# A change to a kernel

A Trainium2 kernel in raw Bass. Each change is traced through the code before it is run; then its result is given, and at the end why.

## The inputs

From the reference program:

~~~python
kernel_name = 'mk_sandwich_d1_jaxref_r8_dc7ed8'
~~~

The reference program's inputs, by name, type and shape:

~~~text
L0_attn_x: float32 [16, 256, 128]
L0_attn_Wq: float32 [8, 128, 16]
L0_attn_bq: float32 [8, 16]
L0_attn_Wk: float32 [8, 128, 16]
L0_attn_bk: float32 [8, 16]
L0_attn_Wv: float32 [8, 128, 16]
L0_attn_bv: float32 [8, 16]
L0_attn_Wc2q: float32 [8, 16, 8]
L0_attn_bc2q: float32 [8, 8]
L0_attn_Wo: float32 [128, 128]
L0_attn_bo: float32 [128]
L0_attn_g1: float32 [128]
L0_attn_beta1: float32 [128]
L0_attn_g2: float32 [128]
L0_attn_beta2: float32 [128]
L0_attn_W1: float32 [128, 512]
L0_attn_b1: float32 [512]
L0_attn_Wm: float32 [512, 8]
L0_attn_bm: float32 [8]
L0_attn_Wqo: float32 [8, 512]
L0_attn_bqo: float32 [512]
L0_attn_W2: float32 [512, 128]
L0_attn_b2: float32 [128]
L0_ffn_gate_w: float32 [128, 8]
L0_ffn_w1: float32 [8, 128, 512]
L0_ffn_b1: float32 [8, 512]
L0_ffn_w2: float32 [8, 512, 128]
L0_ffn_b2: float32 [8, 128]
~~~

## The kernel

This version passes the check below. Parts that the changes do not touch are left out, as marked.

~~~python
from contextlib import ExitStack
import concourse.bass as bass
from concourse import mybir
F32 = mybir.dt.float32
BF16 = mybir.dt.bfloat16
FP16 = mybir.dt.float16
I32 = mybir.dt.int32
ALU = mybir.AluOpType
ACT = mybir.ActivationFunctionType
AX_X = mybir.AxisListType.X
AX_XY = mybir.AxisListType.XY
RMAX = bass.bass_isa.ReduceOp.max
P = 128
PI = 3.141592653589793
LN_EPS = 1e-05
# ... lines 16 to 25 left out
):
    NB, S, C = x_d.shape
    H, _, HD = Wq.shape
    NQ = Wc2q.shape[2]
    FF = W1.shape[1]
    NE, _, EF = ew1.shape
    assert C == P and H * HD == P and S == 2 * P and FF == 4 * P and EF == 4 * P
    TPB = S // P
    NT = NB * TPB
    GT = 4
    NG = NT // GT
    NH = 2
    GH = NG // NH
    TH = NT // NH
    NX = NE + 2
# ... lines 41 to 44 left out
    UW = 2 * TPB * S
    VW = HD + 1
# ... lines 47 to 50 left out
    XS = (NT * P - NE) // TS
    NS = XS + NE
    RB = NT * P // TS + 1
    NBLK = RB * NE // 2 + 1
    ROW = C + 5
    assert UW == 1024 and H * NQ * 2 == P
    ctx = ExitStack()
    with ctx:
        def sb(name, shape, dt=F32):
            return ctx.enter_context(nc.sbuf_tensor(name, shape, dt))
        def sem(name):
            return ctx.enter_context(nc.semaphore(name))
        ps = ctx.enter_context(nc.psum_tensor("ps", [P, 8, 512], F32))
        slot = [ps[:, 2 * i:2 * i + 2, :].rearrange("p a n -> p (a n)") for i in range(3)]
        tbank = ps[:, 6, :]
# ... lines 66 to 72 stand in the diff
        n_off = [0]
        def early(dt, *dims):
            n = 1
            for d in dims:
                n *= d
# ... lines 78 to 84 stand in the diff
            names = "abcd"[:len(dims)]
            return v.rearrange(f"p ({' '.join(names)}) -> p {' '.join(names)}", **dict(zip(names, dims)))
        big = sb("big", [P, 2, HP, UW])
        bigf = big[:, :, :, :].rearrange("p a u w -> p (a u w)")
        s_off = [0]
        def setup(*dims):
# ... lines 91 to 95 left out
            assert s_off[0] <= 8 * UW
# ... lines 97 to 105 left out
        rt = arena[:, 0:6 * NT * NE].rearrange("p (a t e) -> p a t e", a=6, t=NT)
        q_off = [6 * NT * NE]
        def late(n):
            v = arena[:, q_off[0]:q_off[0] + n]
            q_off[0] += n
# ... lines 111 to 116 stand in the diff
        assert q_off[0] <= 13 * 512
        mv_all = sb("mv_all", [P, 2, NT])
        zrow = sb("zrow", [P, ROW])
        u_bias = sb("u_bias", [P, P])
        n2 = sb("n2", [P, NT, 2 * H])
        inv = sb("inv", [P, NT, 2 * H])
        late_s = sb("late_s", [P, 2496])
        qm = late_s[:, 0:8 * TH * NQ].rearrange("p (h k t n) -> p h k t n", h=NH, k=4, t=TH)
        tl = late_s[:, 1024:1024 + 20 * NT].rearrange("p (k t) -> p k t", k=20)
        ex = late_s[:, 1664:1664 + NT * NX].rearrange("p (t n) -> p t n", t=NT)
        lx = late_s[:, 1984:1984 + 2 * NT * NE].rearrange("p (k t e) -> p k t e", k=2, t=NT)
        wuv, b_row, b_perm = (late_s[:, 256 * i:256 * i + 256].rearrange("p (a n) -> p a n", a=2) for i in range(3))
        b_row, b_perm = b_row[0:1], b_perm[0:1]
        vb = sb("vb", [P, NT, H * VW + 16])
        hT = sb("hT", [P, 512])
# ... lines 132 to 138 left out
        ident = sb("ident", [P, P])
# ... lines 140 to 148 left out
        xs_d = nc.dram_tensor("sorted_rows", [NBLK * TS, ROW], F32).ap()
# ... lines 150 to 154 left out
        vecs = sb("vecs", [P, NX])
        vecs_c = sb("vecs_c", [P, NX])
        wo_c = sb("wo_c", [P, C])
        be2c_bc = sb("be2c_bc", [P, C])
        M1 = sb("M1", [P, ZW])
        MB = sb("MB", [P, GT, ZW])
# ... lines 161 to 167 stand in the diff
        stats = sb("stats", [P, GT, 6])
        mv = sb("mv", [P, GT, 2])
        mhalf = sb("mhalf", [P, NT])
# ... lines 171 to 173 left out
        usq = [gb[:, 2 + i, :, :].rearrange("p t n -> p (t n)") for i in range(2)]
        zsq = gb[:, 0, :, :]
        gw_sb = vecs[:, 0:NE]
        tri = sb("tri", [P, P])
        ones = sb("ones", [P, P])
# ... lines 179 to 187 left out
        tri_m = sb("tri_m", [P, P])
        tok_id = sb("tok_id", [P, NT])
        rs = sb("rs", [P, 8, NT])
        sl_i = sb("sl_i", [P, NT], I32)
# ... lines 192 to 242 left out
        consts_ready = sem("consts_ready")
        zeros_ready = sem("zeros_ready")
        x_loaded = [sem(f"x_loaded{i}") for i in range(4)]
        xn_ready, xnT_ps, xnT_ready, uv_ps, u_out, v_out = (sem("p_" + n) for n in "xn xnT_ps xnT uv_ps u_out v_out".split())
        qk_ps, qk_out, qk_split = (sem("a_" + n) for n in "qk_ps qk_out qk_split".split())
        u_split = sem("a_u_split")
        m_split, turn_ps, turn_out = (sem("a_" + n) for n in "m_split turn_ps turn_out".split())
        qk_put, u_put, m_put, qk_in, u_in, m_in = ([sem(f"a_{n}{i}") for i in range(k)] for n, k in
                                                   (("qk_put", 2), ("u_put", 2), ("m_put", 2), ("qk_in", 3), ("u_in", 2), ("m_in", 2)))
        u_zero, stacks_set, wuv_ready, qkw_ready, flag_mins = (sem("a_" + n) for n in "u_zero stacks_set wuv qkw flag_mins".split())
# ... lines 253 to 279 left out
        h_rec = sem("h_rec")
        h_done = sem("h_done")
        zfill = sem("zfill")
# ... lines 283 to 289 stand in the diff
        f_rows = [sem(f"f_rows{i}") for i in range(DEPTH)]
        f_out = [sem(f"f_out{i}") for i in range(DEPTH)]
        fs = {n: sem("f_" + n) for n in (
            "bias xr xT_ps xT h_ps g y_ps yT y_tr wy st var r veps idx idxa nrm res").split()}
# ... lines 294 to 320 left out
        def T(k, h):
            return tl[:, k, h * TH:(h + 1) * TH]
        def rows(g, lo, hi):
            return srow[:, g * GT:(g + 1) * GT, lo:hi]
        def t_of(g):
            return u_sb[:, g * GT:(g + 1) * GT, :]
# ... lines 327 to 363 left out
        def _(sp):
# ... lines 365 to 383 left out
            sp.dma_start(gw_sb[:, :], gate_w).then_inc(post_loaded, 16)
# ... lines 385 to 434 left out
            def zeros(n):
                lo = z_at[0]
                z_at[0] += n
                sp.dma_start(zv[:, lo:lo + n, :], zrow[:, :].unsqueeze(1).to_broadcast([P, n, ROW])).then_inc(z_stored, 16)
# ... lines 439 to 478 left out
            sp.wait_ge(scat, 16 * NT)
# ... lines 480 to 482 left out
            sp.wait_ge(rsem["x"], 1)
# ... lines 484 to 500 left out
        def _(pool):
            nc.gpsimd.memset(bdiag[:, :], 0.0).then_inc(zeros_ready, 1)
            nc.gpsimd.memset(ident[:, :], 0.0).then_inc(consts_ready, 1)
            nc.gpsimd.memset(ident_b[:, :], 0.0).then_inc(consts_ready, 1)
            nc.gpsimd.memset(ident_h[:, :], 0.0).then_inc(consts_ready, 1)
            pool.wait_ge(consts_ready, 3)
            for m in (ident, ident_b, ident_h):
                nc.gpsimd.affine_select(out=m[:, :], in_=m[:, :], compare_op=ALU.not_equal, fill=1.0, base=0,
                                        pattern=[[-1, P]], channel_multiplier=1).then_inc(consts_ready, 1)
            nc.gpsimd.memset(mhalf[:, :], -0.5).then_inc(consts_ready, 1)
            nc.gpsimd.memset(one[:, :], 1.0).then_inc(consts_ready, 1)
            nc.gpsimd.memset(vb[:, :, 0:H * VW].rearrange("p t (h n) -> p t h n", h=H)[:, :, :, HD:VW], 1.0).then_inc(consts_ready, 1)
            nc.gpsimd.memset(vb[:, :, H * VW:H * VW + 16], 1.0).then_inc(consts_ready, 1)
            nc.gpsimd.memset(halfpi[:, :], PI / 2).then_inc(consts_ready, 1)
            nc.gpsimd.memset(e9[:, :], 0.0).then_inc(consts_ready, 1)
            nc.gpsimd.memset(wqoT[:, :, :], 0.0).then_inc(consts_ready, 1)
            nc.gpsimd.memset(mean_at[:, :, :], 0.0).then_inc(consts_ready, 1)
            nc.gpsimd.memset(wA_at[:, :, :], 0.0).then_inc(consts_ready, 1)
            nc.gpsimd.memset(gw_at[:, :, :], 0.0).then_inc(consts_ready, 1)
            nc.gpsimd.memset(MB[:, :, :], 0.0).then_inc(consts_ready, 1)
            nc.gpsimd.memset(ones[:, :], 1.0).then_inc(consts_ready, 1)
            pool.wait_ge(consts_ready, 18)
            nc.gpsimd.memset(mean_at.rearrange("p g n -> p (g n)")[:, 0:GH * 32:33], 1.0 / C).then_inc(consts_ready, 1)
            nc.gpsimd.memset(e9.rearrange("p (r n) -> p r n", n=32)[:, :, NQ:NQ + 1], 1.0).then_inc(consts_ready, 1)
            nc.gpsimd.affine_select(out=tri[:, :], in_=ones[:, :], compare_op=ALU.is_gt, fill=0.0, base=0,
                                    pattern=[[1, P]], channel_multiplier=-1).then_inc(consts_ready, 1)
            nc.gpsimd.iota(pref[:, :], pattern=[[-1, NE]], base=NE, channel_multiplier=0,
                           allow_small_or_imprecise_dtypes=True).then_inc(consts_ready, 1)
            nc.gpsimd.iota(extra_no[:, :], pattern=[[1, XS]], base=0, channel_multiplier=0,
                           allow_small_or_imprecise_dtypes=True).then_inc(consts_ready, 1)
            nc.gpsimd.iota(tok_id[:, :], pattern=[[S, NB], [1, TPB]], base=1, channel_multiplier=TPB,
                           allow_small_or_imprecise_dtypes=True).then_inc(consts_ready, 1)
            def pool_rstd(g):
                pool.wait_ge(st_var, g + 1)
                of_g = mv_all[:, 1, g * GT:(g + 1) * GT]
                nc.gpsimd.tensor_tensor(of_g, of_g, mhalf[:, 0:GT], ALU.pow).then_inc(st_rstd, 1)
            own_steps = [0]
            def chain(ins):
                own_steps[0] += 1
                ins.then_inc(pool_own, 1)
                pool.wait_ge(pool_own, own_steps[0])
# ... lines 542 to 555 left out
            def split_u(b):
# ... lines 557 to 563 left out
                by = inv[:, b * TPB:(b + 1) * TPB, :].rearrange("p t (a h) -> p (t a) h", a=2).unsqueeze(2).to_broadcast([P, 2 * TPB, NQ, H])
# ... lines 565 to 567 left out
            pool.wait_ge(consts_ready, 24)
# ... lines 569 to 574 left out
            pool_rstd(3)
            pool_rstd(4)
            split_qk(1)
            for g in range(5, NG):
# ... lines 579 to 585 stand in the diff
            nc.gpsimd.tensor_copy(be1_cols[:, :], cols[:, 2:3].to_broadcast([P, P])).then_inc(consts_ready, 1)
            nc.gpsimd.tensor_scalar(CE[:, 0:C], ident[:, :], -1.0 / C, None, ALU.add).then_inc(consts_ready, 1)
            pool.wait_ge(flag_all, 2)
# ... lines 589 to 597 left out
            def body(b, par, first, last, slow):
# ... lines 599 to 604 left out
                xb = x_all[:, b * TPB:(b + 1) * TPB, :]
                nc.gpsimd.tensor_tensor(xb, xb, mv_all[:, 0, b * TPB:(b + 1) * TPB].unsqueeze(2).to_broadcast([P, TPB, C]), ALU.subtract)
# ... lines 607 to 609 left out
            for h in range(NH):
                nc.gpsimd.memset(qe9[h][:, :, :], 0.0).then_inc(step["zero"], 1)
            nc.gpsimd.tensor_copy(srow[:, :, C + 1], tok_id[:, :]).then_inc(step["ids"], 1)
            for to, pattern, base in ((side, [[0, NE // 2], [-2, 2]], 1),
# ... lines 614 to 616 left out
                nc.gpsimd.iota(to[:, :], pattern=pattern, base=base, channel_multiplier=0,
                               allow_small_or_imprecise_dtypes=True).then_inc(step["ids"], 1)
            nc.gpsimd.iota(diag.rearrange("p a b -> p (a b)"), pattern=[[1, NE], [-1, NE]], base=0, channel_multiplier=0,
                           allow_small_or_imprecise_dtypes=True).then_inc(step["ids"], 1)
            nc.gpsimd.memset(seg[:, :], 1.0).then_inc(step["ids"], 1)
            nc.gpsimd.memset(seg_in[:, :, :], 0.0).then_inc(step["ids"], 1)
            nc.gpsimd.tensor_tensor(tri_m[:, :], tri[:, :], ones[:, :], ALU.subtract).then_inc(step["ids"], 1)
            pool.wait_ge(step["ids"], 9)
            nc.gpsimd.memset(seg.rearrange("p (e t) -> p e t", t=TH)[:, :, 0], 0.0).then_inc(step["ids"], 1)
            nc.gpsimd.tensor_copy(seg_in[:, :, 0], row_from[:, :]).then_inc(step["ids"], 1)
            def root(src, dst, made, done, n):
                pool.wait_ge(made, n)
                nc.gpsimd.tensor_tensor(dst, src, mhalf[:, 0:TH], ALU.pow).then_inc(done, 1)
            def std_y(h):
                root(T(0, h), T(1, h), step["va"], step["ra"], h + 1)
                pool.wait_ge(step["ra"], h + 1)
                pool.wait_ge(step["zero"], NH)
# ... lines 634 to 654 stand in the diff
                s = DEPTH * i + j
                par = j % 2
                pool.wait_ge(fs["var"], s + 1)
                apart(pool)
                nc.gpsimd.tensor_scalar(fst[:, par, :, 8], fst[:, par, :, 7], LN_EPS, None, ALU.add).then_inc(fs["veps"], 1)
                pool.wait_ge(fs["veps"], s + 1)
                nc.gpsimd.tensor_tensor(fst[:, par, :, 9], fst[:, par, :, 8], mhalf[:, 0:RS], ALU.pow).then_inc(fs["r"], 1)
            def f_store(i, j):
# ... lines 663 to 666 left out
                for t in range(RS):
                    nc.gpsimd.indirect_dma_start(out2, bass.IndirectOffsetOnAxis(ap=fidx[:, j, t:t + 1], axis=0),
                                                 fres[j][:, t, :], None, bounds_check=NT * P - 1,
# ... lines 670 to 678 left out
        def _(act):
# ... lines 680 to 687 left out
            nc.scalar.copy(wT[:, :, :].rearrange("p a n -> p (a n)"), ps[:, 4, 0:2 * P]).then_inc(set_cp, 1)
            def turn_x(g):
                act.wait_ge(xnT_ps, g + 1)
                nc.scalar.copy(xnT[:, g * GT * P:(g + 1) * GT * P], ps[:, 6 + g % 2, :]).then_inc(xnT_ready, 1)
            def take_v(g):
                act.wait_ge(u_out, g + 1)
                if g == 0:
                    act.wait_ge(consts_ready, 18)
                nc.scalar.copy(vb[:, g * GT:(g + 1) * GT, 0:H * VW].rearrange("p t (h n) -> p t h n", h=H)[:, :, :, 0:HD],
                               slot[g % 2].rearrange("p (t a h n) -> p a t h n", t=GT, a=2, h=H)[:, 1]).then_inc(v_out, 1)
            def squares(g):
                if g >= 2:
                    act.wait_ge(nrm_red, g - 1)
                nc.scalar.activation(usq[g % 2], u_sb[:, g * GT:(g + 1) * GT, :].rearrange("p t n -> p (t n)"), ACT.Square).then_inc(nrm_sq, 1)
# ... lines 702 to 710 left out
            def take_u(b):
# ... lines 712 to 714 left out
                nc.scalar.copy(u_turned[b % 2].rearrange("p j s -> p (j s)"), th[:, 0:2 * S]).then_inc(turn_out, 1)
            def take_max(b, r):
# ... lines 717 to 719 left out
                nc.scalar.copy(mrow[:, r, :], tb[0:H, 0:S]).then_inc(turn_out, 1)
# ... lines 721 to 727 left out
            for g in range(NG):
                if g + 2 < NG:
# ... lines 730 to 732 left out
                if g == 3:
                    roots(0)
            take_u(0)
# ... lines 736 to 742 stand in the diff
                    if slow:
                        act.wait_ge(g_f, b * HP + n + 1)
                        src = g_cos
# ... lines 746 to 752 left out
                    nc.scalar.activation(W[par][:, n, :], src, ACT.Sin, scale=PI * (1 - 1e-6)).then_inc(sin_ready, 1)
                def exp(b1, par1, n):
                    act.wait_ge(unit_free, unit_no["log", b1, n] + 1)
                    nc.scalar.activation(W[par1][:, n, :], W[par1][:, n, :], ACT.Exp).then_inc(p_ready, 1)
                def heads_out(b1):
                    act.wait_ge(pv_done, b1 + 2)
                    act.wait_ge(h_tr, b1 + 1)
                    nc.scalar.copy(hT[:, :], hbank).then_inc(h_sb, 1)
# ... lines 761 to 782 left out
            def turn(g):
# ... lines 784 to 786 left out
                nc.scalar.copy(aT[g % 2], ps[:, 0, :]).then_inc(step["aT"], 1)
            def take_acc(h):
                act.wait_ge(step["p1"], GH * (h + 1))
                if h:
                    act.wait_ge(step["acT"], h)
                nc.scalar.copy(acc_s, ps[0:64, 2 + h, :]).then_inc(step["acc"], 1)
            def square_y(g):
# ... lines 794 to 796 left out
                nc.scalar.activation(ysq[g % 2], xnT[:, g * GT * P:(g + 1) * GT * P], ACT.Square).then_inc(step["ysq"], 1)
# ... lines 798 to 800 left out
            def cos(h):
                act.wait_ge(step["ang"], h + 1)
                nc.scalar.activation(qm[:, h, 3, :, :], qm[:, h, 1, :, :], ACT.Sin, bias=halfpi[:, 0:1], scale=-2 * PI).then_inc(step["cos"], 1)
            def turn_qe(g):
# ... lines 805 to 807 left out
                nc.scalar.copy(qeT[g % 2], ps[:, g % 2, 0:P]).then_inc(step["qeT"], 1)
            def square_z(g):
# ... lines 810 to 812 left out
                for i in range(GT):
                    t = g * GT + i
                    sq = nc.scalar.activation(zsq[:, i, :], zregion(g, i)[:, 0:C], ACT.Square, scale=C ** -0.5, accum_out=tl[:, 8, t:t + 1])
                    if i % 2:
                        sq.then_inc(step["zsq"], 1)
            def square_t(g):
                act.wait_ge(step["t"], 2 * g + 2)
                if g:
                    act.wait_ge(step["tsq"], g)
                for i in range(GT):
# ... lines 823 to 832 stand in the diff
                sq.then_inc(step["sqx"], 1)
            def exps(h):
                act.wait_ge(rsem["e"], h + 1)
                d = rt[:, 1, h * TH:(h + 1) * TH, :]
                nc.scalar.activation(d, d, ACT.Exp).then_inc(rsem["s"], 1)
            turn(0)
            turn(1)
            for g in range(NG):
                if g == NG - 1:
                    tanh(0)
                square_y(g)
                if g + 2 < NG:
                    turn(g + 2)
                if g == GH - 1:
# ... lines 847 to 859 left out
            square_t(1)
            square_z(3)
            square_t(2)
# ... lines 863 to 882 stand in the diff
            def f_xr(i, j):
                s = DEPTH * i + j
                act.wait_ge(f_rows[j], 16 * (i + 1))
                if exists(*after(i, j, -2)):
                    act.wait_ge(fs["xT_ps"], s - 1)
                for t in range(RS):
                    xr = nc.scalar.activation(fxr[j % 2][:, t, :], frow[j][:, t, 0:C], ACT.Identity, bias=frow[j][:, t, C + 4:C + 5],
                                              scale=frow[j][:, t, C + 2:C + 3])
                xr.then_inc(fs["xr"], 1)
            def f_xT(i, j):
                act.wait_ge(fs["xT_ps"], DEPTH * i + j + 1)
                nc.scalar.copy(fxT[j % 2], ps[:, 0, 0:TS]).then_inc(fs["xT"], 1)
            def f_body(i, j):
# ... lines 896 to 909 left out
                nc.scalar.activation(fyT[par], ps[:, 5 + 2 * par, 0:TS], ACT.Identity, bias=bias).then_inc(fs["yT"], 1)
# ... lines 911 to 918 left out
        def _(pe):
            pe.sem_inc(pv_done, 1)
            pe.sem_inc(h_tr, 1)
            pe.wait_ge(consts_ready, 4)
# ... lines 923 to 934 left out
            pe.wait_ge(consts_ready, 8)
# ... lines 936 to 994 left out
            def weights_1():
                pe.wait_ge(post_loaded, 16 * 22)
                pe.wait_ge(consts_ready, 31)
# ... lines 998 to 1002 left out
            def weights_2():
                pe.wait_ge(w_dve, 1)
                for i in range(2, FC):
                    nc.tensor.transpose(hbank[:, (i - 2) * P:(i - 1) * P], w1_sb[:, i * P:(i + 1) * P], ident[:, :])
                nc.tensor.matmul(hbank[:, 256:256 + NX], CE[:, 0:C], vecs[:, :], start=True, stop=True).then_inc(w_pe, 1)
# ... lines 1008 to 1024 left out
            turn_x(1)
            pe.wait_ge(xnT_ready, 1)
            pe.wait_ge(wuv_ready, 2)
            make_qk(0, ps[:, 4, :])
# ... lines 1029 to 1035 stand in the diff
                if g + 2 < NG:
                    turn_x(g + 2)
                if g == GH:
                    pe.wait_ge(qk_out, 2)
                    pe.wait_ge(consts_ready, 28)
                if GH <= g < NG - 1:
                    gate_x(2 * (g - GH))
                    gate_x(2 * (g - GH) + 1)
            turn_u(0)
            turn_u(1)
            gate_x(NG - 2)
            gate_x(NG - 1).then_inc(step["xg"], 1)
            pe.wait_ge(v_out, NG)
            max_unit(0, 0)
# ... lines 1050 to 1056 stand in the diff
            max_unit(0, 3)
            turn_max(0, 0)
            def body(b, par, first, last, slow):
                i3 = b % 3
                def guard_unit(n):
# ... lines 1062 to 1065 left out
                    for h in range(2):
                        for kt in range(TPB):
                            c = (h * TPB + kt) * S
                            mm = nc.tensor.matmul(o[:, c:c + S], g_row[:, S + kt * P:S + (kt + 1) * P],
                                                  g_qrow[:, h * S:(h + 1) * S], start=True, stop=True)
                    mm.then_inc(g_ps, 1)
                    pe.wait_ge(g_min, HP * b + n + 1)
                def norm_rows():
                    pe.wait_ge(g_src, b + 1)
                    bank_free("m1", b)
                    for s in range(2):
                        for tt in range(TPB):
                            c = s * S + tt * P
                            mm = nc.tensor.transpose(tbank[0:H, c:c + P], g_norm[:, tt, s * H:(s + 1) * H], ident[:, :])
# ... lines 1080 to 1184 left out
            def of_y(g):
# ... lines 1186 to 1189 left out
                pe.wait_ge(step["ysq"], g + 1)
                nc.tensor.matmul(ps[32:64, 2 + g // GH, :], mean_at[:, g % GH, :], ysq[g % 2],
                                 start=first, stop=last, skip_group_check=True).then_inc(step["p1"], 1)
            def turn_acc(h):
                pe.wait_ge(step["acc"], h + 1)
                for i in range(GT):
                    mm = nc.tensor.transpose(ps[:, 2 + h, i * 64:(i + 1) * 64], acc_s[:, i * P:(i + 1) * P], ident[0:64, 0:64])
                mm.then_inc(step["acT"], 1)
            def turn_qe(g):
                pe.wait_ge(step["qe"], g // GH + 1)
                if g >= 2:
                    pe.wait_ge(step["qeT"], g - 1)
                flat = qe9[g // GH].rearrange("p t n -> p (t n)")
                c = (g % GH) * P
                nc.tensor.transpose(ps[:, g % 2, 0:P], flat[:, c:c + P], ident[:, :]).then_inc(step["qe_ps"], 1)
# ... lines 1205 to 1214 left out
            for g in range(NG + 1):
                if g + 1 < NG:
                    turn(g + 1)
                if g < NG:
                    out_proj(g)
                if g == GH + 1:
# ... lines 1221 to 1240 stand in the diff
                if exists(*after(i, j, -1)):
                    pe.wait_ge(fs["xT"], s)
                for t in range(RS):
                    mm = nc.tensor.transpose(ps[:, 0, t * P:(t + 1) * P], fxr[j % 2][:, t, :], ident[:, :])
# ... lines 1245 to 1284 left out
        def _(dve):
            own_steps = [0]
            def chain(ins):
                own_steps[0] += 1
                ins.then_inc(dve_own, 1)
                dve.wait_ge(dve_own, own_steps[0])
# ... lines 1291 to 1293 left out
            def ln_stats(g):
# ... lines 1295 to 1305 left out
                nc.vector.tensor_scalar(mv_all[:, 1, g * GT:(g + 1) * GT], mv[:, :, 1], LN_EPS, None, ALU.add).then_inc(st_var, 1)
# ... lines 1307 to 1316 left out
            def norm_out(g):
                dve.wait_ge(nrm_sq, g + 1)
                nc.vector.tensor_reduce(n2[:, g * GT:(g + 1) * GT, :].rearrange("p t h -> p (t h)"),
                                        usq[g % 2].rearrange("p (h n) -> p h n", n=NQ), AX_X, ALU.add).then_inc(nrm_red, 1)
            def take_u(g):
                dve.wait_ge(uv_ps, g + 1)
                nc.vector.tensor_tensor(u_sb[:, g * GT:(g + 1) * GT, :], slot[g % 2].rearrange("p (t a n) -> p t a n", t=GT, a=2)[:, :, 0, :],
                                        u_bias[:, :].unsqueeze(1).to_broadcast([P, GT, P]), ALU.add).then_inc(u_out, 1)
# ... lines 1325 to 1346 left out
            scale = [0.5 / HD ** 0.5, 1.0]
            for i in range(2):
                nc.vector.tensor_scalar(wqk[:, i, :].rearrange("p (d h) -> p h d", h=H), wraw[:, i, :].rearrange("p (h d) -> p h d", h=H),
                                        scale[i], None, ALU.mult)
                nc.vector.tensor_scalar(b_perm[:, i, :].rearrange("p (d h) -> p h d", h=H), b_row[:, i, :].rearrange("p (h d) -> p h d", h=H),
                                        scale[i], None, ALU.mult).then_inc(qkw_ready, 1)
# ... lines 1353 to 1407 left out
            def weights_2():
# ... lines 1409 to 1413 left out
                nc.vector.tensor_copy(be2_cols[:, :], vecs_c[:, NE:NE + 1].to_broadcast([P, P]))
                nc.vector.tensor_copy(w1T[:, 2:4, :].rearrange("p c n -> p (c n)"), hbank[:, 0:256]).then_inc(w_dve, 1)
            def weights_3():
# ... lines 1417 to 1422 left out
                nc.vector.tensor_scalar(bg_bc[:, NE:NE + 1], bg_bc[:, NE:NE + 1], 1.0 / C, LN_EPS, ALU.mult, ALU.add)
                nc.vector.tensor_scalar(M1[:, :], CE[:, :], cols[:, 0:1], None, ALU.mult).then_inc(set_cp, 1)
            def weights_4():
                dve.wait_ge(w_pe, 4)
                for g in range(GH):
# ... lines 1428 to 1431 left out
                    mb = nc.vector.tensor_copy(MB[r, i, :], hbank[r, 0:ZW])
                mb.then_inc(set_cp, 1)
            chain(nc.vector.reciprocal(std0[:, :], mv_all[:, 1, :]))
# ... lines 1435 to 1443 stand in the diff
            nc.vector.tensor_scalar(flag[:, :], small[:, 0:1], 1.001 * EPS_COS ** 2, None, ALU.is_lt).then_inc(flag_ready, 1)
            top(0, 2)
            top(0, 3)
            def body(b, par, first, last, slow):
# ... lines 1448 to 1463 left out
                def mask(n):
                    for h in range(2):
                        mk = nc.vector.tensor_scalar(g_qrow[:, h * S:(h + 1) * S], g_row[:, 0:S],
                                                     ident[0:H, 2 * n + h:2 * n + h + 1], None, ALU.mult)
# ... lines 1468 to 1475 left out
                def logits(n):
                    dve.wait_ge(unit_ready, unit_no["log", b, n] + 1)
                    nc.vector.scalar_tensor_tensor(W[par][:, n, :], W[par][:, n, :], 0.05, slot_of("log", b, n),
                                                   ALU.mult, ALU.add).then_inc(unit_free, 1)
# ... lines 1480 to 1522 left out
            def var_y(h):
                dve.wait_ge(step["acT"], h + 1)
                nc.vector.tensor_scalar(T(0, h).rearrange("p (g i) -> p g i", i=GT), turned(h, 32, 1)[:, :, :, 0], LN_EPS, None, ALU.add).then_inc(step["va"], 1)
            def angle(h):
# ... lines 1527 to 1530 left out
                nc.vector.tensor_tensor(q, q, bA_bc[:, :].unsqueeze(1).to_broadcast([P, TH, NQ]), ALU.add).then_inc(step["q8"], 1)
# ... lines 1532 to 1545 left out
            def weigh(g):
                for p in range(2):
                    t = g * GT + 2 * p
                    dve.wait_ge(step["zsq"], 2 * g + p + 1)
                    z = zview(g, 0, ZW)[:, p]
                    nc.vector.tensor_tensor(u_sb[:, t:t + 2, :], z[:, :, 0:C], g2_bc.unsqueeze(1).to_broadcast([P, 2, C]), ALU.mult)
                    nc.vector.tensor_copy(ex[:, t:t + 2, :], z[:, :, C:ZW]).then_inc(step["t"], 1)
            def var_z(h):
                dve.wait_ge(step["zsq"], NG * (h + 1))
                nc.vector.scalar_tensor_tensor(T(2, h), T(0, h), LN_EPS, T(8, h), ALU.mult, ALU.add).then_inc(step["vb"], 1)
            def var_o(h):
                mt, st = (ex[:, h * TH:(h + 1) * TH, i] for i in range(2))
                dve.wait_ge(step["t"], NG * (h + 1))
                chain(nc.vector.tensor_tensor(T(12, h), mt, mt, ALU.mult))
                dve.wait_ge(step["tsq"], GH * (h + 1))
                chain(nc.vector.tensor_tensor(T(13, h), T(9, h), T(12, h), ALU.subtract))
                dve.wait_ge(step["rb"], h + 1)
                chain(nc.vector.tensor_tensor(T(14, h), T(13, h), T(3, h), ALU.mult))
                chain(nc.vector.tensor_tensor(T(15, h), T(14, h), st, ALU.add))
                chain(nc.vector.tensor_tensor(T(16, h), T(15, h), T(3, h), ALU.mult))
                nc.vector.tensor_scalar(T(4, h), T(16, h), bg_bc[:, NE:NE + 1], None, ALU.add).then_inc(step["vc"], 1)
                chain(nc.vector.tensor_tensor(T(11, h), T(3, h), mt, ALU.mult))
            def gate_o(h):
                gt = ex[:, h * TH:(h + 1) * TH, 2:NX]
                lw = lx[:, 1, h * TH:(h + 1) * TH, :]
                chain(nc.vector.tensor_tensor(lw, gt, T(3, h).unsqueeze(2).to_broadcast([P, TH, NE]), ALU.mult))
                chain(nc.vector.tensor_tensor(lw, lw, bg_bc[:, 0:NE].unsqueeze(1).to_broadcast([P, TH, NE]), ALU.add))
            def logits(h):
                lo, lw = lx[:, 0, h * TH:(h + 1) * TH, :], lx[:, 1, h * TH:(h + 1) * TH, :]
                dve.wait_ge(step["rc"], h + 1)
                chain(nc.vector.tensor_tensor(T(10, h), T(11, h), T(5, h), ALU.mult))
                chain(nc.vector.tensor_tensor(lw, lw, T(5, h).unsqueeze(2).to_broadcast([P, TH, NE]), ALU.mult))
                chain(nc.vector.tensor_tensor(lo, lo, lw, ALU.add))
            def add_shift(g):
                dve.wait_ge(step["rb"], g // GH + 1)
                for i in range(GT):
                    t = g * GT + i
                    s1 = nc.vector.scalar_tensor_tensor(u_sb[:, t, :], u_sb[:, t, :], tl[:, 3, t:t + 1], be2c_bc[:, :], ALU.mult, ALU.add)
                s1.then_inc(step["s1"], 1)
            def add_x(g):
                dve.wait_ge(step["s1"], g + 1)
                dve.wait_ge(step["rc"], g // GH + 1)
                for i in range(GT):
# ... lines 1589 to 1597 stand in the diff
                top, first = (rs[:, i, h * TH:(h + 1) * TH] for i in range(2))
                over_e = lambda v: v.unsqueeze(2).to_broadcast([P, TH, NE])
                over_t = lambda v: v.unsqueeze(1).to_broadcast([P, TH, NE])
                chain(nc.vector.tensor_reduce(top, lo, AX_X, ALU.max))
                nc.vector.tensor_tensor(d, lo, over_e(top), ALU.subtract)
                chain(nc.vector.tensor_tensor(pick, lo, over_e(top), ALU.is_equal))
                chain(nc.vector.tensor_tensor(pick, pick, over_t(pref[:, :]), ALU.mult))
                chain(nc.vector.tensor_reduce(first, pick, AX_X, ALU.max))
                chain(nc.vector.tensor_tensor(pick, pick, over_e(first), ALU.is_equal))
                nc.vector.tensor_tensor(rt[:, 0, h * TH:(h + 1) * TH, :], pick, over_t(side[:, :]), ALU.mult).then_inc(rsem["p"], 1)
            def flat(k, h):
                return rt[:, k, h * TH:(h + 1) * TH, :].rearrange("p t e -> p (t e)")
            def last_row(h):
                return flat(4, h).rearrange("p (e t) -> p e t", t=TH)[:, :, TH - 1]
            def places(h):
                pick = rt[:, 2, h * TH:(h + 1) * TH, :]
                at = rt[:, 3, h * TH:(h + 1) * TH, :]
                dve.wait_ge(step["ids"], 11)
                dve.wait_ge(rsem["p"], 2 * h + 2)
                chain(nc.vector.tensor_tensor(flat(3, h).rearrange("p (e t) -> p e t", t=TH),
                                              ps[:, 2 + h, 0:TH * NE].rearrange("p (t e) -> p e t", e=NE), seg_in[:, :, :], ALU.add))
                chain(nc.vector.tensor_tensor_scan(flat(4, h), seg[:, :], flat(3, h), 0.0, ALU.mult, ALU.add))
                if h + 1 < NH:
                    nc.vector.tensor_copy(seg_in[:, :, 0], last_row(h))
                chain(nc.vector.tensor_tensor(at, flat(4, h).rearrange("p (e t) -> p t e", t=TH),
                                              ps[:, 2 + h, TH * NE:2 * TH * NE].rearrange("p (t e) -> p t e", e=NE), ALU.add))
                chain(nc.vector.tensor_tensor(at, at, pick, ALU.mult))
                chain(nc.vector.tensor_reduce(rs[:, 6, h * TH:(h + 1) * TH], at, AX_X, ALU.add))
                nc.vector.tensor_copy(sl_i[:, h * TH:(h + 1) * TH], rs[:, 6, h * TH:(h + 1) * TH]).then_inc(rsem["i"], 1)
            def weight_in(h):
                d = rt[:, 1, h * TH:(h + 1) * TH, :]
                dve.wait_ge(step["rd"], h + 1)
                nc.vector.tensor_tensor(d, d, T(7, h).unsqueeze(2).to_broadcast([P, TH, NE]), ALU.mult).then_inc(rsem["e"], 1)
                nc.vector.tensor_copy(srow[:, h * TH:(h + 1) * TH, C + 2], T(7, h))
                nc.vector.scalar_tensor_tensor(srow[:, h * TH:(h + 1) * TH, C + 4], T(7, h), -1.0, T(10, h), ALU.mult, ALU.mult)
                nc.vector.tensor_tensor(srow[:, h * TH:(h + 1) * TH, C + 3], mv_all[:, 0, h * TH:(h + 1) * TH], T(10, h), ALU.subtract)
            def weight_out(h):
                dve.wait_ge(rsem["s"], h + 1)
                chain(nc.vector.tensor_reduce(rs[:, 0, h * TH:(h + 1) * TH], rt[:, 1, h * TH:(h + 1) * TH, :], AX_X, ALU.add))
                nc.vector.reciprocal(srow[:, h * TH:(h + 1) * TH, C], rs[:, 0, h * TH:(h + 1) * TH]).then_inc(step["xr"], 1)
            for g in range(GH + 2):
                first_sum(g)
            var_y(0)
            first_sum(GH + 2)
            angle(0)
            first_sum(GH + 3)
# ... lines 1644 to 1646 left out
            weigh(0)
            angle(1)
            fold(1)
            weigh(1)
            weigh(2)
            queries(1)
# ... lines 1653 to 1684 stand in the diff
            add_shift(7)
            add_x(7)
            best(1)
            var_x(1)
            places(1)
            weight_in(1)
            weight_out(1)
            cnt, til, end, beg, at = (rs[:, 2 + i, 0:NE] for i in range(5))
            over_x = lambda v: v.unsqueeze(1).to_broadcast([P, XS, NE])
            x_no = extra_no[:, :].unsqueeze(2).to_broadcast([P, XS, NE])
            te = rt[:, 5, 0:NS, :]
            low, high, to_x = rt[:, 0, 0:XS, :], rt[:, 1, 0:XS, :], rs[:, 7, 0:XS]
            nc.vector.tensor_scalar(te[:, 0:NE, :], diag[:, :, :], 0.0, None, ALU.is_equal)
            chain(nc.vector.tensor_tensor(cnt, last_row(NH - 1), row_from[:, :], ALU.subtract))
# ... lines 1699 to 1702 left out
            chain(nc.vector.tensor_tensor_scan(end, ones[:, 0:NE], til, 0.0, ALU.mult, ALU.add))
# ... lines 1704 to 1719 left out
            nc.vector.tensor_copy(exp_i[:, 0, NE:NS], rs[:, 1, 0:XS]).then_inc(rsem["x"], 1)
# ... lines 1721 to 1729 left out
            def f_weigh(i, j):
# ... lines 1731 to 1741 left out
                nc.vector.tensor_scalar(fidx_f[:, j, :], frow[j][:, :, C + 1], 0.0, 2.0 * NT * P, ALU.is_equal, ALU.mult).then_inc(fs["idxa"], 1)
# ... lines 1743 to 1753 left out
            def f_finish(i, j):
# ... lines 1755 to 1762 left out
                for t in range(RS):
                    add = nc.vector.scalar_tensor_tensor(fres[j][:, t, :], frow[j][:, t, 0:C], frow[j][:, t, C + 3:C + 4], fwy[par][:, t, :],
# ... lines 1765 to 1796 left out
~~~

## The check

Each version is built for the chip and then run in the instruction-level simulator with its race detector on. The run must end, and the outputs must be finite and agree with the reference within bounds. A version can fail by a data race, a semaphore race, a deadlock, NaN or inf, wrong values, a read of memory that it has not written, or a refusal by the build. The simulator fills memory that was never written with NaN and refuses most reads of bytes that still belong to an earlier tile.

## Change 1, to the kernel above

~~~diff
--- before.py
+++ after.py
@@ -66,7 +66,7 @@
         hbank = ps[:, 7, :]
         x_all = sb("x_all", [P, NT, C])
         arena = sb("arena", [P, 13 * 512])
-        proj = sb("proj", [P, NT * (ROW + C)])
+        proj = sb("proj", [P, 31 * S])
         u_sb = sb("u_sb", [P, NT, P])
         projf = proj[:, :]
         srow = projf[:, 0:NT * ROW].rearrange("p (t n) -> p t n", t=NT)
@@ -78,7 +78,7 @@
             n = n if dt == F32 else n // 2
             v = projf[:, n_off[0]:n_off[0] + n]
             n_off[0] += n
-            assert n_off[0] <= NT * (ROW + C)
+            assert n_off[0] <= 31 * S and NT * ROW <= 31 * S
             v = v if dt == F32 else v.bitcast(dt)
             if len(dims) == 1:
                 return v
@@ -111,6 +111,7 @@
             return v
         aT = [late(GT * P) for i in range(2)]
         ysq = [late(GT * P) for i in range(2)]
+        tx = [late(GT * P) for i in range(2)]
         qe9 = [late(TH * 32).rearrange("p (t n) -> p t n", t=TH) for i in range(NH)]
         qeT = [late(P) for i in range(2)]
         acc_s = late(GT * P)[0:64]
@@ -161,7 +162,8 @@
         bg_bc = sb("bg_bc", [P, NE + 1])
         mean_w = sb("mean_w", [P, 2])
         wA_at = sb("wA_at", [P, GH, 32])
-        gw_at = sb("gw_at", [P, GH, 32])
+        gw_at = sb("gw_at", [P, GH, 64])
+        d2 = sb("d2", [P, NT])
         mean_at = sb("mean_at", [P, GH, 32])
         std0 = sb("std0", [P, NT])
         xnT = sb("xnT", [P, NT * P])
@@ -283,7 +285,7 @@
         z_stored = sem("z_stored")
         step = {n: sem("c_" + n) for n in (
             "zero at_ps aT y_ps y xg ysq p1 acc acT va ra qe q8 tanh ang cos sa qe_ps qeT z_ps zsq t tsq "
-            "vb rb vc rc s1 x2c sqx vd rd xr ids").split()}
+            "tx dot vb rb vc rc s1 x2c sqx vd rd xr ids").split()}
         rsem = {n: sem("r_" + n) for n in "p e x i s".split()}
         scat = sem("scat")
         f_w = [sem(f"f_w{i}") for i in range(DEPTH)]
@@ -579,7 +581,7 @@
                 pool_rstd(g)
             pool.wait_ge(post_loaded, 16 * 22)
             for g in range(GH):
-                nc.gpsimd.tensor_copy(gw_at[:, g, g * NE:(g + 1) * NE], gw_sb[:, :]).then_inc(consts_ready, 1)
+                nc.gpsimd.tensor_copy(gw_at[:, g, 16 * g:16 * g + NE + 1], vecs[:, 0:NE + 1]).then_inc(consts_ready, 1)
             split_u(0)
             split_u(1)
             nc.gpsimd.tensor_copy(b1c_bc[:, :, :], b1c[:, :].unsqueeze(2).to_broadcast([P, FC, P])).then_inc(consts_ready, 1)
@@ -634,21 +636,33 @@
                 nc.gpsimd.tensor_tensor(qe9[h][:, :, NQ], T(0, h), T(1, h), ALU.mult).then_inc(step["sa"], 1)
             std_y(0)
             std_y(1)
+            def times_x(g):
+                pool.wait_ge(step["t"], 2 * g + 2)
+                if g >= 2:
+                    pool.wait_ge(step["dot"], g - 1)
+                nc.gpsimd.tensor_tensor(tx[g % 2].rearrange("p (t c) -> p t c", t=GT), t_of(g), x_all[:, g * GT:(g + 1) * GT, :], ALU.mult).then_inc(step["tx"], 1)
+            for g in range(GH - 1):
+                times_x(g)
             root(T(2, 0), T(3, 0), step["vb"], step["rb"], 1)
+            times_x(GH - 1)
             root(T(4, 0), T(5, 0), step["vc"], step["rc"], 1)
-            root(T(2, 1), T(3, 1), step["vb"], step["rb"], 2)
-            root(T(4, 1), T(5, 1), step["vc"], step["rc"], 2)
             root(T(6, 0), T(7, 0), step["vd"], step["rd"], 1)
             def scatter(h, lo, hi):
                 pool.wait_ge(rsem["i"], h + 1)
                 pool.wait_ge(step["xr"], h + 1)
                 for t in range(h * TH + lo, h * TH + hi):
+                    if t % GT == 0:
+                        pool.wait_ge(step["x2c"], t // GT + 1)
                     nc.gpsimd.indirect_dma_start(xs_d, bass.IndirectOffsetOnAxis(ap=sl_i[:, t:t + 1], axis=0),
                                                  srow[:, t, 0:ROW], None).then_inc(scat, 16)
             pool.wait_ge(z_stored, 16 * (NB + 4))
-            scatter(0, 0, GT)
+            scatter(0, 0, 2)
+            root(T(2, 1), T(3, 1), step["vb"], step["rb"], 2)
+            scatter(0, 2, 4)
+            root(T(4, 1), T(5, 1), step["vc"], step["rc"], 2)
+            scatter(0, 4, 12)
             root(T(6, 1), T(7, 1), step["vd"], step["rd"], 2)
-            scatter(0, GT, TH)
+            scatter(0, 12, TH)
             scatter(1, 0, TH)
             out2 = out.rearrange("b s c -> (b s) c")
             def f_rstd(i, j):
@@ -736,7 +750,7 @@
             take_u(1)
             roots(1)
             act.wait_ge(step["xg"], 1)
-            nc.scalar.copy(usq[0][0:64], ps[0:64, 5, :]).then_inc(step["xg"], 1)
+            nc.scalar.copy(usq[0], ps[:, 5, :]).then_inc(step["xg"], 1)
             take_max(0, 0)
             def body(b, par, first, last, slow):
                 def sin(n):
@@ -823,10 +837,21 @@
                     t = g * GT + i
                     sq = nc.scalar.activation(ysq[0][:, i * P:(i + 1) * P], u_sb[:, t, :], ACT.Square, scale=C ** -0.5, accum_out=tl[:, 9, t:t + 1])
                 sq.then_inc(step["tsq"], 1)
+            def dot_x(g):
+                act.wait_ge(step["tx"], g + 1)
+                if g:
+                    act.wait_ge(step["dot"], g)
+                for i in range(GT):
+                    t = g * GT + i
+                    dx = nc.scalar.activation(ysq[1][:, i * P:(i + 1) * P], tx[g % 2][:, i * P:(i + 1) * P], ACT.Identity, scale=1.0 / C,
+                                              accum_out=tl[:, 17, t:t + 1])
+                dx.then_inc(step["dot"], 1)
             def square_x(g):
                 act.wait_ge(step["x2c"], g + 1)
-                if g:
-                    act.wait_ge(step["sqx"], g)
+                if g == GH:
+                    act.wait_ge(step["dot"], GH)
+                else:
+                    act.wait_ge(step["sqx"], g - GH)
                 for i in range(GT):
                     t = g * GT + i
                     sq = nc.scalar.activation(ysq[1][:, i * P:(i + 1) * P], srow[:, t, 0:C], ACT.Square, scale=C ** -0.5, accum_out=tl[:, 17, t:t + 1])
@@ -863,20 +888,22 @@
             turn_qe(4)
             turn_qe(5)
             square_t(3)
+            dot_x(0)
+            dot_x(1)
+            dot_x(2)
+            dot_x(3)
             square_z(4)
+            nc.scalar.activation(hT[:, 0:1], mhalf[:, 0:1], ACT.Exp)
             turn_qe(6)
             square_z(5)
             square_t(4)
+            exps(0)
             turn_qe(7)
             square_z(6)
             square_t(5)
             square_z(7)
             square_t(6)
             square_t(7)
-            for g in range(GH):
-                square_x(g)
-            nc.scalar.activation(hT[:, 0:1], mhalf[:, 0:1], ACT.Exp)
-            exps(0)
             for g in range(GH, NG):
                 square_x(g)
             exps(1)
@@ -1029,7 +1056,7 @@
             make_qk(1, ps[:, 5, :])
             def gate_x(g):
                 h = g // GH
-                return nc.tensor.matmul(ps[32 * h:32 * h + 32, 5, :], gw_at[:, g % GH, :], xnT[:, g * GT * P:(g + 1) * GT * P],
+                return nc.tensor.matmul(ps[64 * h:64 * h + 64, 5, :], gw_at[:, g % GH, :], xnT[:, g * GT * P:(g + 1) * GT * P],
                                         start=(g % GH == 0), stop=(g % GH == GH - 1), skip_group_check=True)
             for g in range(NG):
                 make_uv(g)
@@ -1050,7 +1077,7 @@
             max_unit(0, 1)
             pe.wait_ge(step["xg"], 2)
             for i in range(GT):
-                mm = nc.tensor.transpose(ps[:, 4, i * 64:(i + 1) * 64], usq[0][0:64, i * P:(i + 1) * P], ident[0:64, 0:64])
+                mm = nc.tensor.transpose(ps[:, 4, i * P:(i + 1) * P], usq[0][:, i * P:(i + 1) * P], ident[:, :])
             mm.then_inc(step["xg"], 1)
             pe.wait_ge(step["xg"], 4)
             max_unit(0, 2)
@@ -1221,20 +1248,23 @@
                     turn_acc(0)
                 if g:
                     of_y(g - 1)
+            def count_rows(h):
+                pe.wait_ge(rsem["p"], 2 * h + 1)
+                m = rt[:, 0, h * TH:(h + 1) * TH, :].rearrange("p t e -> p (t e)")
+                nc.tensor.matmul(ps[:, 2 + h, 0:TH * NE], ones[:, :], m, start=True, stop=True)
+                nc.tensor.matmul(ps[:, 2 + h, TH * NE:2 * TH * NE], tri_m[:, :], m, start=True, stop=True).then_inc(rsem["p"], 1)
             turn_acc(1)
             for h in range(NH):
                 for g in range(GH * h, GH * (h + 1)):
+                    if g == NG - 1:
+                        count_rows(0)
                     if g % GH == 0:
                         turn_qe(g)
                         turn_qe(g + 1)
                     second_sum(g)
                     if g % GH and g + 1 < GH * (h + 1):
                         turn_qe(g + 1)
-            for h in range(NH):
-                pe.wait_ge(rsem["p"], 2 * h + 1)
-                m = rt[:, 0, h * TH:(h + 1) * TH, :].rearrange("p t e -> p (t e)")
-                nc.tensor.matmul(ps[:, 2 + h, 0:TH * NE], ones[:, :], m, start=True, stop=True)
-                nc.tensor.matmul(ps[:, 2 + h, TH * NE:2 * TH * NE], tri_m[:, :], m, start=True, stop=True).then_inc(rsem["p"], 1)
+            count_rows(1)
             def f_in(i, j):
                 s = DEPTH * i + j
                 pe.wait_ge(fs["xr"], s + 1)
@@ -1435,9 +1465,11 @@
             top(0, 0)
             top(0, 1)
             dve.wait_ge(step["xg"], 3)
-            nc.vector.tensor_tensor(lx[:, 0, :, :].rearrange("p (g i) e -> p g i e", i=GT),
-                                    ps[:, 4, 0:GT * 64].rearrange("p (i g e) -> p g i e", i=GT, e=NE),
-                                    std0.rearrange("p (g i) -> p g i", i=GT).unsqueeze(3).to_broadcast([P, NG, GT, NE]), ALU.mult).then_inc(step["xg"], 1)
+            gates_x = ps[:, 4, :].rearrange("p (i g e) -> p g i e", i=GT, e=16)
+            std_gi = std0.rearrange("p (g i) -> p g i", i=GT)
+            nc.vector.tensor_tensor(d2.rearrange("p (g i) -> p g i", i=GT), gates_x[:, :, :, NE], std_gi, ALU.mult)
+            nc.vector.tensor_tensor(lx[:, 0, :, :].rearrange("p (g i) e -> p g i e", i=GT), gates_x[:, :, :, 0:NE],
+                                    std_gi.unsqueeze(3).to_broadcast([P, NG, GT, NE]), ALU.mult).then_inc(step["xg"], 1)
             dve.wait_ge(flag_all, 3)
             nc.vector.tensor_tensor(small[:, 0:1], small[:, 6:7], small[:, 7:8], ALU.mult).then_inc(flag_all, 1)
             dve.wait_ge(flag_all, 4)
@@ -1589,9 +1621,21 @@
                     t = g * GT + i
                     x2 = nc.vector.scalar_tensor_tensor(srow[:, t, 0:C], u_sb[:, t, :], tl[:, 5, t:t + 1], x_all[:, t, :], ALU.mult, ALU.add)
                 x2.then_inc(step["x2c"], 1)
+            def dots():
+                dve.wait_ge(step["dot"], GH)
+                chain(nc.vector.tensor_tensor(T(18, 0), T(17, 0), T(3, 0), ALU.mult))
+                chain(nc.vector.scalar_tensor_tensor(T(18, 0), d2[:, 0:TH], 1.0 / C, T(18, 0), ALU.mult, ALU.add))
+                chain(nc.vector.tensor_scalar(T(12, 0), T(4, 0), -LN_EPS, None, ALU.add))
+                chain(nc.vector.tensor_tensor(T(19, 0), std0[:, 0:TH], std0[:, 0:TH], ALU.mult))
+            def var_by_parts():
+                dve.wait_ge(step["rc"], 1)
+                chain(nc.vector.tensor_tensor(T(12, 0), T(12, 0), T(5, 0), ALU.mult))
+                chain(nc.vector.scalar_tensor_tensor(T(12, 0), T(18, 0), 2.0, T(12, 0), ALU.mult, ALU.add))
+                chain(nc.vector.tensor_tensor(T(12, 0), T(12, 0), T(5, 0), ALU.mult))
+                nc.vector.tensor_tensor(T(6, 0), T(12, 0), T(19, 0), ALU.add).then_inc(step["vd"], 1)
             def var_x(h):
                 chain(nc.vector.tensor_tensor(T(12, h), T(10, h), T(10, h), ALU.mult))
-                dve.wait_ge(step["sqx"], GH * (h + 1))
+                dve.wait_ge(step["sqx"], GH)
                 nc.vector.scalar_tensor_tensor(T(6, h), T(17, h), LN_EPS, T(12, h), ALU.add, ALU.subtract).then_inc(step["vd"], 1)
             def best(h):
                 lo, d, pick = lx[:, 0, h * TH:(h + 1) * TH, :], rt[:, 1, h * TH:(h + 1) * TH, :], rt[:, 2, h * TH:(h + 1) * TH, :]
@@ -1653,32 +1697,33 @@
             var_z(0)
             weigh(3)
             var_o(0)
+            dots()
             gate_o(0)
             weigh(4)
+            var_by_parts()
+            logits(0)
+            best(0)
             add_shift(0)
+            places(0)
             weigh(5)
+            weight_in(0)
+            add_x(0)
+            weight_out(0)
+            weigh(6)
             add_shift(1)
-            weigh(6)
-            logits(0)
-            add_x(0)
             add_x(1)
+            weigh(7)
             var_z(1)
-            weigh(7)
             add_shift(2)
             add_x(2)
+            var_o(1)
+            gate_o(1)
             add_shift(3)
             add_x(3)
-            var_o(1)
-            gate_o(1)
-            best(0)
-            var_x(0)
             add_shift(4)
+            logits(1)
+            add_x(4)
             add_shift(5)
-            places(0)
-            logits(1)
-            weight_in(0)
-            add_x(4)
-            weight_out(0)
             add_x(5)
             add_shift(6)
             add_x(6)
~~~

### Trace

1. The hunks in order.
 - `proj` shrinks to 31*S and the `early` assert follows it.
 - `tx` (two arena buffers) is added. `gw_at` grows to [P, GH, 64], `d2` is new, and semaphores `tx` and `dot` are new.
 - Pool: the `gw_at` copies take NE+1 columns at 16*g; `times_x` is added; roots and scatters are reordered, with `x2c` waits added.
 - ACT: the bank 5 copy covers 128 partitions; `dot_x` is added; `square_x` keeps groups 4..7 only; `exps(0)` moves earlier.
 - PE: `gate_x` writes 64 partitions per half in bank 5; the bank 4 transposes are 128 wide; `count_rows(0)` runs before `second_sum(7)`.
 - DVE: `d2`, `dots` and `var_by_parts` replace `var_x(0)`, and the tail is reordered.

2. Sizes. UW = 1024 gives TPB = 2 and S = 256. `add_x(7)` and the `late_s` offsets give NG = 8, NT = 32, NE = 8, NQ = 8, TH = 16, GH = 4. `proj` goes from 32*261 = 8352 to 7936 floats, and `srow` needs 32*133 = 4256. The `early` calls are not printed, so their sum cannot be formed. SBUF loses 1664 B in `proj` and gains 512 + 128 B, a net shrink.

3. Arena: `rt` 1536, `aT` to 2560, `ysq` to 3584, `tx` to 4608, `qe9` to 5632, `qeT` to 5888, `acc_s` to 6400. The limit is 13*512 = 6656, so the assert holds. `tx` occupies columns that `qe9` held, which Pool already memset in this phase. The earlier arena aliases at the tail are not printed.

4. Gate weights. For g = 0 columns 0..8 are written, for g = 3 columns 48..56, inside 64. The memset of `gw_at` precedes `pool.wait_ge(consts_ready, 18)`, and the copies come after `post_loaded` 16*22. The count stays 24 + 4 = 28, which PE awaits. Column NE of `vecs` is taken as be2, since `be2_cols` copies `vecs_c[:, NE:NE+1]`; its load is not printed.

5. Does the wider `gate_x` break accumulation? Half 0 writes partitions 0..63, half 1 writes 64..127. By the Trainium skill's PSUM page, a first matmul clears only the written quadrants of its bank, so the start at g = 4 clears quadrants 2 and 3 and leaves half 0's sums. All 128 partitions are written before ACT reads `ps[:, 5, :]` after `xg` ≥ 1.

6. Layout of bank 4. Transpose i puts input partition 64h + 16(g%4) + e at column i*128 + 16g + e. The DVE view `"p (i g e) -> p g i e"` with e = 16 gives 4*8*16 = 512 columns, matching. The extra half of bank 4 belongs to the slot that `max_unit(0, 2)` awaits through `xg` ≥ 4. Each DVE instruction has one PSUM input.

7. Algebra. `x2 = x_c + T5*u`, with `u = t*T3 + be2c`. `dot_x` yields sum(t*x)/C. T18 = T17*T3 + d2/C, where d2 = std0*(xn·be2) = x_c·be2. Because x_c has zero mean, centring be2 changes nothing. T12 = T4 - eps = var(u). The result T5*(T5*var(u) + 2*T18) + std0² is var(x2) + eps, since std0² holds var(x) + eps. The old formula, T17 + eps - T10², is the same quantity. The Pool subtract of `mv_all[:, 0]` makes `x_all` centred before `times_x`.

8. Buffer reuse. `times_x(2)` writes `tx[0]` after `dot` ≥ 1, and `times_x(3)` writes `tx[1]` after `dot` ≥ 2. `t_of(g)` needs `t` ≥ 2g+2, and `weigh` increments twice per group. Could `add_shift(0)` overwrite `u_sb` under Pool? `dots` precedes it on DVE and waits `dot` ≥ 4, which follows all four `tx`. `square_t` reads close through `tsq` ≥ 4 in `var_o(0)`, and ≥ 8 in `var_o(1)` ahead of `add_shift(4)`. The dump `ysq[1]` is ordered by `dot` ≥ g; `square_x(4)` waits `dot` ≥ 4, later ones `sqx` ≥ g-4.

9. First possible cycle. `var_o(0)` waits `rb` ≥ 1. Pool reaches that root after `times_x(2)`, which needs `dot_x(0)`. ACT reaches it after `square_t(3)`, which needs `weigh(3)`, already issued before `var_o(0)`. `turn_qe(5)` on ACT needs PE's `turn_qe(5)`, which precedes `second_sum(4)`. `times_x(3)` then lets `dot_x(3)` and `dots` finish, and `root(T(4, 0)...)` needs only `var_o(0)`. No cycle.

10. Second possible cycle. `places(0)` waits `p` ≥ 2 from `count_rows(0)`, after `second_sum(6)` on PE. The body of `second_sum` is not printed. Banks 0/1 hold `turn_qe` output and 2/3 the turned accumulators, so the z regions appear to be banks 4..7, two groups. `second_sum(6)` would then need `weigh(4)`, which is before `best(0)`. ACT supplies `turn_qe(6)` before `square_z(5)`. `exps(0)` waits `e` ≥ 1 from `weight_in(0)`, which needs `weigh(5)`; its `square_z(5)` is ahead of `exps(0)`. `weight_in(0)` needs `rd` ≥ 1 from Pool before any scatter. PE's `second_sum(7)` and ACT's `square_z(7)` follow freely.

11. Third. `scatter(0, 0, 2)` needs `i`, `xr` and `x2c` ≥ 1: `places(0)`, `weight_out(0)` and `add_x(0)` all precede `var_o(1)`, which awaits the following root. `root(T(4, 1)...)` needs `vc` = 2, and `logits(1)` comes after that. `scatter(0, 4, 12)` needs `x2c` ≥ 3, from `add_x(2)` before `var_o(1)`. `var_x(1)` waits `sqx` ≥ 4, and exactly four increments remain.

12. Does the removed `sqx` wait expose scattered rows? The new `x2c` wait at each t % 4 == 0 covers groups 0..7. Columns C to C+4 are written before `xr`. `p` steps 1 (DVE), 2 (PE), 3, 4; `places(0)` waits 2 before `best(1)`, so increments do not mix. Bank 2's printed DVE readers precede `best(0)`, which gates `count_rows(0)`. `side` is read in `best(0)` before the `ids` wait, but `rc` ≥ 1 in `logits(0)` comes from a later Pool instruction.

13. Weighing: no printed line yields a fault. The riskiest access is `add_shift(0)` overwriting `u_sb` after the new Pool reads, closed by `dve.wait_ge(step["dot"], GH)`. The remaining doubt lies in the unseen `early` sum, the semaphore total and the body of `second_sum`. The forecast is a pass.

Verdict before the run: it passes the check (chance of passing: 83 in 100).

### Result

The version passed the check. It also gave the right result on a Trainium2 chip.

## Why change 1 passed

A near version deadlocked:

~~~text
DeadlockException: Deadlock detected!
simulate(): machine quiescent with 18 timeline(s) still parked — deadlock:
  core 0 I-10577: parked on SemWait { wait: SyncWait { sync_type: semaphore, id: 205, ant_name: Some("r_p"), wait_mode: sem_ge_imm, wait_value: Some(2), wait_reg: None }, receive_overhead_ns: 7 }
  core 0 I-1638: parked on SemWait { wait: SyncWait { sync_type: semaphore, id: 208, ant_name: Some("r_i"), wait_mode: sem_ge_imm, wait_value: Some(1), wait_reg: None }, receive_overhead_ns: 8 }
  core 0 I-3297: parked on SemWait { wait: SyncWait { sync_type: semaphore, id: 206, ant_name: Some("r_e"), wait_mode: sem_ge_imm, wait_value: Some(1), wait_reg: None }, receive_overhead_ns: 8 }
[cut]
~~~

From that version to this one:

~~~diff
--- before.py
+++ after.py
@@ -1249,7 +1249,14 @@
                 if g:
                     of_y(g - 1)
+            def count_rows(h):
+                pe.wait_ge(rsem["p"], 2 * h + 1)
+                m = rt[:, 0, h * TH:(h + 1) * TH, :].rearrange("p t e -> p (t e)")
+                nc.tensor.matmul(ps[:, 2 + h, 0:TH * NE], ones[:, :], m, start=True, stop=True)
+                nc.tensor.matmul(ps[:, 2 + h, TH * NE:2 * TH * NE], tri_m[:, :], m, start=True, stop=True).then_inc(rsem["p"], 1)
             turn_acc(1)
             for h in range(NH):
                 for g in range(GH * h, GH * (h + 1)):
+                    if g == NG - 1:
+                        count_rows(0)
                     if g % GH == 0:
                         turn_qe(g)
@@ -1258,9 +1265,5 @@
                     if g % GH and g + 1 < GH * (h + 1):
                         turn_qe(g + 1)
-            for h in range(NH):
-                pe.wait_ge(rsem["p"], 2 * h + 1)
-                m = rt[:, 0, h * TH:(h + 1) * TH, :].rearrange("p t e -> p (t e)")
-                nc.tensor.matmul(ps[:, 2 + h, 0:TH * NE], ones[:, :], m, start=True, stop=True)
-                nc.tensor.matmul(ps[:, 2 + h, TH * NE:2 * TH * NE], tri_m[:, :], m, start=True, stop=True).then_inc(rsem["p"], 1)
+            count_rows(1)
             def f_in(i, j):
                 s = DEPTH * i + j
~~~

Most fragile is where PE counts the first half's rows. `best(0)` and `places(0)` now run on DVE between `weigh(4)` and `weigh(5)`, and `exps(0)` on ACT stands ahead of `turn_qe(7)`. The line that keeps it right is `if g == NG - 1: count_rows(0)`, which puts the count on PE before `second_sum(7)`.

The near version counts only after every `second_sum`. Its message fits a ring: `r_p` at 2 is the wait in `places(0)`, `r_e` at 1 the one in `exps(0)`, and `r_i` at 1 Pool's `scatter(0, 0, 2)`. PE's own wait is cut. Likely it stands in `second_sum(7)`, on the `qeT` that ACT's `turn_qe(7)` gives, or on a z bank that `weigh(5)` frees; the body is left out. Both lie behind the parked waits: ACT needs `weight_in(0)`, and DVE needs PE's count.

With the count moved, `second_sum(6)` needs ACT's `turn_qe(6)`, which stands before `exps(0)`. PE then raises `p` to 2, DVE reaches `weight_in(0)`, and ACT goes on. The rule comes from the code's queue order and the message: a producer must not be queued behind work that needs its consumer to have moved on.

The trace in hindsight. The forecast was right. Step 10 decided it: it puts `count_rows(0)` after `second_sum(6)` and finds `turn_qe(6)` ahead of `exps(0)`. It did not say that ACT's `turn_qe(7)` sits behind `exps(0)`, the likely link that closes the near version's ring, and step 13 named the `u_sb` overwrite as riskiest instead. The arena end 6400, the 1664 B and the counts `x2c` ≥ 3 and `sqx` ≥ 4 recount correctly. Step 10 rested on the left-out body of `second_sum`, "appear to be banks 4..7" being a guess; step 4 took the load of be2 on trust. The pass settles the doubts over the `early` sum and the semaphore total, and the chip run gave the right result.

To carry over. When consumers move earlier on several in-order queues, follow the producer's queue too: check that no instruction ahead of it needs work queued behind those consumers' waits.
